# Constant fills for the padding columns, the ones rows and the LoRA bias columns moved from Pool to the Vector engine, with new semaphore waits around them

A Trainium2 kernel in raw Bass, reviewed for correctness before it was run.

## The reference

~~~python
import numpy as np
import jax
import jax.numpy as jnp
def _softmax(x, axis=-1):
    return jax.nn.softmax(x, axis=axis)
def _gelu(x):
    return jax.nn.gelu(x, approximate=True)
def _silu(x):
    return jax.nn.silu(x)
def _sigmoid(x):
    return jax.nn.sigmoid(x)
def _layernorm(x, axis=-1, eps=1e-05):
    m = jnp.mean(x, axis=axis, keepdims=True)
    v = jnp.var(x, axis=axis, keepdims=True)
    return (x - m) / jnp.sqrt(v + eps)
def _scatter_add(tgt, idx, src, axis=0):
    return tgt.at[idx].add(src)
def _segment_sum(src, seg, n):
    return jax.ops.segment_sum(src, seg, n)
kernel_name = 'mk_adaln_ffn_d1_seqx_r4_00b0e8'
def setup_inputs(seed: int=0):
    np.random.seed(seed)
    _w = jnp.asarray
    def _rec_inputs():
        import jax
        import jax.numpy as jnp
        _rk = jax.random.key(seed)
        x = -0.000125 + 0.9999 * jax.random.normal(jax.random.fold_in(_rk, 1), (32, 64, 1024), jnp.float32)
        _lenS = 64 - jax.random.randint(jax.random.fold_in(_rk, 7), (32,), 0, max(1, 64 // 4) + 1, jnp.int32)
        _lenS2 = 64 - jax.random.randint(jax.random.fold_in(_rk, 8), (32,), 0, max(1, 64 // 4) + 1, jnp.int32)
        cond_128 = 0.0061147 + 1.02565 * jax.random.normal(jax.random.fold_in(_rk, 11), (32, 128), jnp.float32)
        fside_S_0 = -0.022604 + 0.987366 * jax.random.normal(jax.random.fold_in(_rk, 12), (64,), jnp.float32)
        return (x, cond_128, fside_S_0)
    x, cond_128, fside_S_0 = _rec_inputs()
    def _L0_cond_setup():
        import jax, jax.numpy as jnp
        import numpy as np
        from jax import lax
        N, C_IN, L = (32, 64, 1024)
        C_OUT, K, GROUPS = (64, 9, 4)
        C_DIM, PAD, STRIDE = (128, 4, 1)
        key = jax.random.key(seed)
        k1, k2, k3, k4, k5 = jax.random.split(key, 5)
        x = jax.random.normal(k1, (N, C_IN, L), dtype=jnp.float32)
        c = jax.random.normal(k2, (N, C_DIM), dtype=jnp.float32)
        weight = jax.random.normal(k3, (C_OUT, C_IN // GROUPS, K), dtype=jnp.float32)
        c_weight = jax.random.normal(k4, (C_OUT, C_DIM), dtype=jnp.float32)
        bias = jax.random.normal(k5, (C_OUT,), dtype=jnp.float32)
        return {'x': x, 'c': c, 'weight': weight, 'c_weight': c_weight, 'bias': bias}
    _L0_cond_all = _L0_cond_setup()
    _L0_cond_in = {k: v for k, v in _L0_cond_all.items() if k in ('weight', 'c_weight')}
    del _L0_cond_all
    def _L0_ffn_setup():
        import jax, jax.numpy as jnp
        import numpy as np
        SCALE = 16.0 / 8.0
        key = jax.random.key(seed)
        ks = jax.random.split(key, 6)
        B, S, IN, OUT, E, R = (4, 512, 1024, 1024, 4, 8)
        x = jax.random.normal(ks[0], (B, S, IN), dtype=jnp.float32)
        W = jax.random.normal(ks[1], (OUT, IN), dtype=jnp.float32) * 0.02
        b = jax.random.normal(ks[2], (OUT,), dtype=jnp.float32) * 0.02
        A = jax.random.normal(ks[3], (E, R, IN), dtype=jnp.float32) * 0.02
        Bm = jax.random.normal(ks[4], (E, OUT, R), dtype=jnp.float32) * 0.02
        Wr = jax.random.normal(ks[5], (E, IN), dtype=jnp.float32) * 0.02
        return {'x': x, 'W': W, 'b': b, 'A': A, 'Bm': Bm, 'Wr': Wr}
    _L0_ffn_all = _L0_ffn_setup()
    _L0_ffn_in = {k: v for k, v in _L0_ffn_all.items() if k in ('W', 'b', 'A', 'Bm', 'Wr')}
    del _L0_ffn_all
    return {'x': x, 'cond_128': cond_128, 'fside_S_0': fside_S_0, 'L0_cond_weight': _L0_cond_in['weight'], 'L0_cond_c_weight': _L0_cond_in['c_weight'], 'L0_ffn_W': _L0_ffn_in['W'], 'L0_ffn_b': _L0_ffn_in['b'], 'L0_ffn_A': _L0_ffn_in['A'], 'L0_ffn_Bm': _L0_ffn_in['Bm'], 'L0_ffn_Wr': _L0_ffn_in['Wr']}
def reference(x, cond_128, fside_S_0, L0_cond_weight, L0_cond_c_weight, L0_ffn_W, L0_ffn_b, L0_ffn_A, L0_ffn_Bm, L0_ffn_Wr):
    import jax
    import jax.numpy as jnp
    def _L0_cond_ref(x, c, weight, c_weight, bias):
        import jax, jax.numpy as jnp
        import numpy as np
        from jax import lax
        N, C_IN, L = (32, 64, 1024)
        C_OUT, K, GROUPS = (64, 9, 4)
        C_DIM, PAD, STRIDE = (128, 4, 1)
        out = lax.conv_general_dilated(x, weight, window_strides=(STRIDE,), padding=[(PAD, PAD)], dimension_numbers=('NCH', 'OIH', 'NCH'), feature_group_count=GROUPS)
        ctx = jnp.einsum('nd,od->no', c, c_weight)
        out = out + ctx[:, :, None] + bias[None, :, None]
        return out
    def _L0_ffn_ref(x, W, b, A, Bm, Wr):
        import jax, jax.numpy as jnp
        import numpy as np
        SCALE = 16.0 / 8.0
        base_out = jnp.einsum('bsi,oi->bso', x, W) + b
        gates = jax.nn.softmax(jnp.einsum('bsi,ei->bse', x, Wr), axis=-1)
        proj_r = jnp.einsum('bsi,eri->bser', x, A)
        lora_out = jnp.einsum('bser,eor->bseo', proj_r, Bm)
        lora_mix = jnp.einsum('bse,bseo->bso', gates * SCALE, lora_out)
        return base_out + lora_mix
    x = x + _L0_ffn_ref(_L0_cond_ref(x, cond_128, L0_cond_weight, L0_cond_c_weight, fside_S_0), L0_ffn_W, L0_ffn_b, L0_ffn_A, L0_ffn_Bm, L0_ffn_Wr)
    return x
_drawn_inputs = setup_inputs
def setup_inputs(seed=0):
    import zlib
    import numpy as np
    out = dict(_drawn_inputs(seed))
    spreads = {}
    factors = {'L0_ffn_b': 30.598}
    for name, (base, spread) in spreads.items():
        noise = np.random.default_rng([zlib.crc32(name.encode()), seed]).standard_normal(out[name].shape)
        drawn = base * np.exp(spread * noise) if base else spread * noise
        out[name] = jnp.asarray(drawn.astype(out[name].dtype))
    for name, factor in factors.items():
        out[name] = (out[name] * factor).astype(out[name].dtype)
    return out
~~~

## The kernel before

This version failed with a data race:

~~~text
RaceCondition: Serialization hazard (Pool instruction with Q7 core 0 writing SBUF partitions 64-79 then Pool instruction with Q7 core 4 writing SBUF partitions 64-79): the earlier instruction is Pool instruction #19 and engine Pool is only synchronized with Pool instructions through #8 when the current instruction issues; two Q7 cores both reading, or both writing, the same 16 SBUF partitions at the same time can corrupt data and hang the Pool engine (seen on trn2 hardware). Make the Pool engine wait for the earlier instruction's completion before it issues the current one.
Earlier instruction:
I-136 :  PL Memset out=[dt.float32@xp_set+66176:[[1032, 64], [129, 8]]] mode=Const constant=0  update:S[edges_ready]++1
Current instruction:
I-137 :  PL Memset out=[dt.float32@mix_parts_set+96:[[128, 128], [1, 32]]] mode=Const constant=0  update:S[pool_step]++1
~~~

~~~python
from contextlib import ExitStack
import concourse.bass as bass
from concourse import mybir
F32 = mybir.dt.float32
F32R = mybir.dt.float32r
ALU = mybir.AluOpType
ACT = mybir.ActivationFunctionType
AX_X = mybir.AxisListType.X
P = 128
BANK = 512
UNROLL = 2
LORA_SCALE = 2.0
def adaln_ffn(nc, x, cond, bias, conv_w, c_weight, W, b, A, Bm, Wr, out):
    N, C, L = x.shape
    C_OUT, CI, K = conv_w.shape
    COND = cond.shape[1]
    M = W.shape[0]
    EXPERTS, RANK = A.shape[0], A.shape[1]
    G = C // CI
    O = C_OUT // G
    R = L // P
    HALF = R // 2
    PAIR = P // C
    TILES = N // PAIR
    ER = EXPERTS * RANK
    HEAD = EXPERTS + ER
    COLS = HEAD + M
    MT = M // P
    SPLIT = 354
    BOUNDS = [0, SPLIT, 2 * SPLIT, COLS]
    NB = len(BOUNDS) - 1
    GN = PAIR * G
    RB = BANK // P
    assert C == C_OUT and K == 2 * HALF + 1 and R * CI == P and R * O == P and PAIR == 2
    assert G * P == BANK and R == 2 * RB and COLS - 2 * SPLIT <= BANK and TILES % UNROLL == 0
    LAST = TILES - UNROLL
    G_HI, G_HI2, G_LO, ONES = 0, ER, 2 * ER, 3 * ER
    x_rows = x.rearrange("n c l -> (n c) l")
    out_rows = out.rearrange("n c l -> (n c) l")
    with ExitStack() as ctx:
        def sb(name, shape, dt=F32):
            return ctx.enter_context(nc.sbuf_tensor(name, shape, dt))
        def sem(name):
            return ctx.enter_context(nc.semaphore(name))
        x_sb = sb("x_sb", [P, 2, L])
        y_sb = sb("y_sb", [P, 2, M])
        xt = sb("xt", [P, GN, R, CI])
        xp = sb("xp", [P, GN, P + 1])
        h32 = sb("h32", [P, R, P])
        h_hi = sb("h_hi", [P, 2, R, P], F32R)
        h_lo = sb("h_lo", [P, 2, R, P], F32R)
        w_hi = sb("w_hi", [P, R, COLS], F32R)
        w_lo = sb("w_lo", [P, R, COLS], F32R)
        w_nat = sb("w_nat", [P, MT, L])
        head_nat = sb("head_nat", [HEAD, L])
        toep = sb("toep", [P, 2, G, R, O])
        band = sb("band", [C_OUT, R, 2 * R, CI])
        conv_nat = sb("conv_nat", [C_OUT, CI * K])
        cond_nat = sb("cond_nat", [N, COND])
        cw_nat = sb("cw_nat", [C_OUT, COND])
        cond_t = sb("cond_t", [COND, N + C_OUT])
        bias_sb = sb("bias_sb", [N, C_OUT])
        shift = sb("shift", [N, C_OUT])
        shift_diag = sb("shift_diag", [N, N, C_OUT])
        shift_all = sb("shift_all", [P, N * C_OUT])
        ident = sb("ident", [P, P])
        ones = sb("ones", [N, P])
        bm_nat = sb("bm_nat", [P, MT, EXPERTS, RANK])
        b_nat = sb("b_nat", [P, MT])
        up_nat = sb("up_nat", [P, MT, P])
        up = sb("up", [P, M], F32R)
        gate = sb("gate", [P, 8])
        gates = sb("gates", [P, EXPERTS])
        mixed = sb("mixed", [P, ER])
        mix_parts = sb("mix_parts", [P, P])
        mix_t = sb("mix_t", [P, P], F32R)
        ps = ctx.enter_context(nc.psum_tensor("ps", [P, 8, BANK], F32))
        SETUP_BANKS = [NB, NB + 1, NB + 2]
        PREP = 2 * NB
        x_loaded = [sem(f"x_loaded{i}") for i in range(2)]
        x_copied = sem("x_copied")
        y_stored = [sem(f"y_stored{i}") for i in range(2)]
        w_loaded = [sem(f"w_loaded{i}") for i in range(MT)]
        conv_loaded = sem("conv_loaded")
        cond_loaded = sem("cond_loaded")
        head_loaded = sem("head_loaded")
        up_loaded = sem("up_loaded")
        ident_ready = sem("ident_ready")
        pool_step = sem("pool_step")
        edges_ready = sem("edges_ready")
        band_ready = sem("band_ready")
        up_parts = sem("up_parts")
        setup_done = sem("setup_done")
        act_took = sem("act_took")
        dve_took = sem("dve_took")
        w_hi_ready = sem("w_hi_ready")
        diag_ready = sem("diag_ready")
        turned = sem("turned")
        xt_ready = sem("xt_ready")
        blocked = sem("blocked")
        xp_ready = sem("xp_ready")
        conv_done = sem("conv_done")
        h_ready = sem("h_ready")
        h_hi_ready = sem("h_hi_ready")
        h_lo_ready = sem("h_lo_ready")
        head_done = sem("head_done")
        max_ready = sem("max_ready")
        exp_ready = sem("exp_ready")
        gate_step = sem("gate_step")
        mix_ready = sem("mix_ready")
        mix_turned = sem("mix_turned")
        mix_t_ready = sem("mix_t_ready")
        y_done = sem("y_done")
        y_ready = sem("y_ready")
        GATE_STEPS = 5
        SETUP = [("toep", 0), ("toep", 1), ("cond", 0), ("ctx", 0)]
        SETUP += [("shift", i) for i in range(N * C_OUT // BANK)]
        SETUP += [("head", 0)]
        SETUP += [("w", (mt, half)) for mt in range(MT) for half in range(2)]
        SETUP += [("up", 0), ("up", 1)]
        BY_ACT = ("toep", "cond", "shift", "up")
        def place(kind, index):
            return SETUP.index((kind, index))
        def setup_bank(k):
            return ps[:, SETUP_BANKS[k % 3], :]
        def taken(eng, k):
            mine = SETUP[k][0] in BY_ACT
            n = sum((kind in BY_ACT) == mine for kind, _ in SETUP[:k + 1])
            eng.wait_ge(act_took if mine else dve_took, n)
        def uses(t, buf, ago=0):
            return (t - buf - ago) * 8 + 16
        W_NEED = [0] + [-(-(BOUNDS[i + 1] - HEAD) // P) for i in range(NB)]
        block = ctx.enter_context(nc.Block())
        @block.sync
        def _(sp):
            def load_x(u, row):
                sp.dma_start(x_sb[:, u, :], x_rows[bass.ds(row, P), :]).then_inc(x_loaded[u], 16)
            sp.dma_start(conv_nat[:], conv_w.rearrange("o c k -> o (c k)")).then_inc(conv_loaded, 16)
            load_x(0, 0)
            for mt in range(MT):
                sp.dma_start(w_nat[:, mt, :], W[mt * P:(mt + 1) * P, :]).then_inc(w_loaded[mt], 16)
            load_x(1, P)
            def store(buf, row):
                sp.dma_start(out_rows[bass.ds(row, P), :], y_sb[:, buf, :]).then_inc(y_stored[buf], 16)
            def slot(t, u):
                sp.wait_ge(x_copied, t + 1)
                load_x(u, (t + 2) * P)
                sp.wait_ge(y_ready, t + 1)
                store(u, t * P)
            with sp.Fori(0, LAST // UNROLL) as pair:
                for u in range(UNROLL):
                    slot(pair * UNROLL + u, u)
            for u in range(UNROLL):
                sp.wait_ge(y_ready, LAST + u + 1)
                store(u, (LAST + u) * P)
            for buf in range(2):
                sp.wait_ge(y_stored[buf], 16 * TILES // 2)
        @block.gpsimd
        def _(pool):
            nc.gpsimd.memset(ident[:], 0.0).then_inc(pool_step, 1)
            pool.wait_ge(pool_step, 1)
            nc.gpsimd.affine_select(out=ident[:], in_=ident[:], compare_op=ALU.not_equal, fill=1.0,
                                    base=0, pattern=[[-1, P]], channel_multiplier=1).then_inc(ident_ready, 1)
            nc.gpsimd.memset(band[:], 0.0).then_inc(pool_step, 1)
            pool.wait_ge(pool_step, 2)
            pool.wait_ge(conv_loaded, 16)
            for r in range(R):
                last = nc.gpsimd.tensor_copy(band[:, r, r:r + K, :],
                                             conv_nat[:].rearrange("p (c k) -> p k c", k=K))
                last.then_inc(band_ready, 1)
            nc.gpsimd.memset(ones[:], 1.0).then_inc(edges_ready, 1)
            nc.gpsimd.memset(xp[0:P // 2, :, 0:1], 0.0).then_inc(edges_ready, 1)
            nc.gpsimd.memset(xp[P // 2:P, :, P:P + 1], 0.0).then_inc(edges_ready, 1)
            nc.gpsimd.memset(mix_parts[:, ONES:P], 0.0).then_inc(pool_step, 1)
            nc.gpsimd.memset(up_nat[:, :, ONES:P], 0.0).then_inc(edges_ready, 1)
            pool.wait_ge(pool_step, 3)
            nc.gpsimd.memset(mix_parts[:, ONES:ONES + 2], 1.0).then_inc(edges_ready, 1)
        @block.tensor
        def _(pe):
            def turn(out_ap, in_ap):
                n = in_ap.shape[0]
                return pe.transpose(out_ap, in_ap, ident[0:n, 0:n])
            def turn_x(u, half):
                bank = ps[:, PREP + half, :]
                src = x_sb[:, u, :].rearrange("p (j r) -> p r j", r=R)
                for i in range(RB):
                    last = turn(bank[:, i * P:(i + 1) * P], src[:, half * RB + i, :])
                last.then_inc(turned, 1)
            def block_x(s):
                for g in range(G):
                    last = turn(ps[:, PREP + s, g * P:(g + 1) * P],
                                xt[:, s * G + g, :, :].rearrange("p r c -> p (r c)"))
                last.then_inc(blocked, 1)
            def convolve(s):
                for g in range(G):
                    for i in range(2):
                        last = pe.matmul(ps[:, PREP + s, g * P:(g + 1) * P], xp[:, s * G + g, i:i + P],
                                         toep[:, i, g, :, :].rearrange("p r o -> p (r o)"),
                                         start=(i == 0), stop=(i == 1))
                last.then_inc(conv_done, 1)
            def product(buf, i, rs):
                a, z = BOUNDS[i], BOUNDS[i + 1]
                acc = ps[:, NB * buf + i, 0:z - a]
                for r in rs:
                    for lhs, rhs in ((h_hi, w_hi), (h_hi, w_lo), (h_lo, w_hi)):
                        last = pe.matmul(acc, lhs[:, buf, r, :], rhs[:, r, a:z],
                                         start=(r == 0 and lhs is h_hi and rhs is w_hi),
                                         stop=(r == R - 1 and lhs is h_lo))
                if rs[-1] == R - 1 and i == 0:
                    last.then_inc(head_done, 1)
            def lora_up(buf, t):
                pe.wait_ge(mix_t_ready, t + 1)
                for i in range(NB):
                    a = max(BOUNDS[i], HEAD)
                    z = BOUNDS[i + 1]
                    pe.matmul(ps[:, NB * buf + i, a - BOUNDS[i]:z - BOUNDS[i]], mix_t[:], up[:, a - HEAD:z - HEAD],
                              start=False, stop=True, skip_group_check=True).then_inc(y_done, 1)
            def setup(k):
                kind, index = SETUP[k]
                bank = setup_bank(k)
                if k >= 3:
                    taken(pe, k - 3)
                if kind == "toep":
                    pe.wait_ge(band_ready, R)
                    for r in range(R):
                        src = band[:, r, index * R:(index + 1) * R, :].rearrange("p l c -> p (l c)")
                        last = turn(bank[:, r * C_OUT:(r + 1) * C_OUT], src)
                elif kind == "cond":
                    pe.wait_ge(cond_loaded, 48)
                    turn(bank[:, 0:N], cond_nat[:])
                    last = turn(bank[:, N:N + C_OUT], cw_nat[:])
                elif kind == "ctx":
                    taken(pe, place("cond", 0))
                    last = pe.matmul(bank[0:N, 0:C_OUT], cond_t[:, 0:N], cond_t[:, N:N + C_OUT],
                                     start=True, stop=True)
                elif kind == "shift":
                    if index == 0:
                        pe.wait_ge(diag_ready, 1)
                        pe.wait_ge(edges_ready, 1)
                    n = BANK // C_OUT
                    last = pe.matmul(bank, ones[:], shift_diag[:, index * n:(index + 1) * n, :]
                                     .rearrange("p n o -> p (n o)"), start=True, stop=True)
                elif kind == "head":
                    pe.wait_ge(head_loaded, 32)
                    src = head_nat[:].rearrange("p (j r) -> p r j", r=R)
                    for r in range(R):
                        last = turn(bank[:, r * HEAD:(r + 1) * HEAD], src[:, r, :])
                elif kind == "w":
                    mt, half = index
                    if half == 0:
                        pe.wait_ge(w_loaded[mt], 16)
                    src = w_nat[:, mt, :].rearrange("p (j r) -> p r j", r=R)
                    for i in range(RB):
                        last = turn(bank[:, i * P:(i + 1) * P], src[:, half * RB + i, :])
                elif kind == "up":
                    if index == 0:
                        pe.wait_ge(up_parts, 5)
                    for i in range(MT // 2):
                        last = turn(bank[:, i * P:(i + 1) * P], up_nat[:, index * MT // 2 + i, :])
                last.then_inc(setup_done, 1)
            pe.wait_ge(ident_ready, 1)
            pe.wait_ge(x_loaded[0], 16)
            turn_x(0, 0)
            turn_x(0, 1)
            setup(place("toep", 0))
            setup(place("toep", 1))
            setup(place("cond", 0))
            pe.wait_ge(xt_ready, 2)
            block_x(0)
            block_x(1)
            setup(place("ctx", 0))
            taken(pe, place("toep", 1))
            for s in range(2):
                pe.wait_ge(xp_ready, s + 1)
                convolve(s)
            for k in range(place("shift", 0), place("w", (0, 0))):
                setup(k)
            def tile(t, u, first=False, last=False):
                buf, nxt = u, 1 - u
                for i in range(NB):
                    for rs in ((0, 1), (2, 3), (4, 5), (6, 7)):
                        step = (i, rs[0])
                        if first and rs[0] == 0:
                            for k in range(place("w", (W_NEED[i], 0)), place("w", (W_NEED[i + 1] - 1, 1)) + 1):
                                setup(k)
                            taken(pe, place("w", (W_NEED[i + 1] - 1, 1)))
                        if step == (0, 0):
                            pe.wait_ge(h_lo_ready, t + 1)
                        product(buf, i, rs)
                        if first and step == (2, 4):
                            setup(place("up", 0))
                            setup(place("up", 1))
                        if step == (2, 4):
                            pe.wait_ge(h_ready, 2 * t + 2)
                            pe.wait_ge(mix_ready, t + 1)
                            if not last:
                                pe.wait_ge(h_ready, 2 * t + 4)
                            turn(ps[:, PREP, 0:P], mix_parts[:]).then_inc(mix_turned, 1)
                        if last:
                            continue
                        if step == (0, 0):
                            pe.wait_ge(x_loaded[nxt], uses(t + 1, nxt))
                            if not first:
                                pe.wait_ge(mix_t_ready, t)
                            turn_x(nxt, 0)
                        if step == (0, 2):
                            pe.wait_ge(h_ready, 2 * t + 2)
                            turn_x(nxt, 1)
                        if step == (0, 6):
                            pe.wait_ge(xt_ready, 2 * t + 4)
                            block_x(0)
                            block_x(1)
                        if step == (1, 2):
                            pe.wait_ge(xp_ready, 2 * t + 3)
                            convolve(0)
                        if step == (1, 6):
                            pe.wait_ge(xp_ready, 2 * t + 4)
                            convolve(1)
                if first:
                    taken(pe, place("up", 1))
                lora_up(buf, t)
            tile(0, 0, first=True)
            tile(1, 1)
            with pe.Fori(1, LAST // UNROLL) as pair:
                for u in range(UNROLL):
                    tile(pair * UNROLL + u, u)
            for u in range(UNROLL):
                tile(LAST + u, u, last=(u == UNROLL - 1))
        @block.scalar
        def _(act):
            act.dma_start(cond_nat[:], cond).then_inc(cond_loaded, 16)
            act.dma_start(cw_nat[:], c_weight).then_inc(cond_loaded, 16)
            act.dma_start(bias_sb[:], bias.rearrange("(a o) -> a o", a=1).broadcast_to([N, C_OUT])).then_inc(cond_loaded, 16)
            act.dma_start(head_nat[0:EXPERTS, :], Wr).then_inc(head_loaded, 16)
            act.dma_start(head_nat[EXPERTS:HEAD, :], A.rearrange("e r l -> (e r) l")).then_inc(head_loaded, 16)
            for e in range(EXPERTS):
                act.dma_start(bm_nat[:, :, e, :], Bm[e].rearrange("(m p) r -> p m r", p=P)).then_inc(up_loaded, 16)
            act.dma_start(b_nat[:], b.rearrange("(m p) -> p m", p=P), allow_slow_non_contiguous=True).then_inc(up_loaded, 16)
            def take_blocks(s, n):
                act.wait_ge(blocked, n)
                src = ps[:, PREP + s, :].rearrange("p (g j) -> p g j", g=G)
                nc.scalar.copy(xp[0:P // 2, s * G:(s + 1) * G, 1:P + 1], src[0:P // 2])
                nc.scalar.copy(xp[P // 2:P, s * G:(s + 1) * G, 0:P], src[P // 2:P]).then_inc(xp_ready, 1)
            def copy_x(t, u):
                act.wait_ge(x_loaded[u], uses(t, u))
                if not isinstance(t, int) or t >= 2:
                    act.wait_ge(y_stored[u], uses(t, u, 2))
                nc.scalar.copy(y_sb[:, u, :], x_sb[:, u, :]).then_inc(x_copied, 1)
            def round_h(buf, t):
                act.wait_ge(h_ready, 2 * t + 2)
                nc.scalar.copy(h_hi[:, buf, :, :], h32[:]).then_inc(h_hi_ready, 1)
            def setup(k):
                kind, index = SETUP[k]
                bank = setup_bank(k)
                act.wait_ge(setup_done, k + 1)
                if kind == "toep":
                    nc.scalar.copy(toep[:, index, :, :, :].rearrange("p g r o -> p r g o"),
                                   bank.rearrange("p (r g o) -> p r g o", r=R, g=G)).then_inc(act_took, 1)
                elif kind == "cond":
                    nc.scalar.copy(cond_t[:], bank[:, 0:N + C_OUT]).then_inc(act_took, 1)
                elif kind == "shift":
                    nc.scalar.copy(shift_all[:, index * BANK:(index + 1) * BANK], bank).then_inc(act_took, 1)
                elif kind == "head":
                    nc.scalar.copy(w_hi[:, :, 0:HEAD],
                                   bank[:, 0:R * HEAD].rearrange("p (r c) -> p r c", r=R)).then_inc(w_hi_ready, 1)
                elif kind == "w":
                    mt, half = index
                    a = HEAD + mt * P
                    nc.scalar.copy(w_hi[:, half * RB:(half + 1) * RB, a:a + P],
                                   bank.rearrange("p (r c) -> p r c", r=RB)).then_inc(w_hi_ready, 1)
                elif kind == "up":
                    nc.scalar.copy(up[:, index * BANK:(index + 1) * BANK], bank).then_inc(act_took, 1)
            setup(place("toep", 0))
            setup(place("toep", 1))
            setup(place("cond", 0))
            take_blocks(0, 1)
            take_blocks(1, 2)
            copy_x(0, 0)
            for k in range(place("shift", 0), place("w", (0, 0))):
                setup(k)
            round_h(0, 0)
            for k in range(place("w", (0, 0)), len(SETUP) - 2):
                setup(k)
            def tile(t, u, first=False, last=False):
                buf = u
                if not last:
                    take_blocks(0, 2 * t + 3)
                    take_blocks(1, 2 * t + 4)
                act.wait_ge(max_ready, t + 1)
                nc.scalar.activation(gate[:, 4:4 + EXPERTS], ps[:, NB * buf, 0:EXPERTS], ACT.Exp,
                                     bias=gate[:, 0:1], accum_out=gate[:, 1:2]).then_inc(exp_ready, 1)
                if not last:
                    round_h(1 - buf, t + 1)
                    copy_x(t + 1, 1 - buf)
                if first:
                    setup(place("up", 0))
                    setup(place("up", 1))
                act.wait_ge(mix_turned, t + 1)
                nc.scalar.copy(mix_t[:], ps[:, PREP, 0:P]).then_inc(mix_t_ready, 1)
            tile(0, 0, first=True)
            tile(1, 1)
            with act.Fori(1, LAST // UNROLL) as pair:
                for u in range(UNROLL):
                    tile(pair * UNROLL + u, u)
            for u in range(UNROLL):
                tile(LAST + u, u, last=(u == UNROLL - 1))
        @block.vector
        def _(dve):
            def take_x(half, n):
                dve.wait_ge(turned, n)
                slot = (half * RB + HALF) % R
                nc.vector.tensor_copy(xt[:, :, slot:slot + RB, :].rearrange("p n r c -> p r n c"),
                                      ps[:, PREP + half, :].rearrange("p (r n c) -> p r n c", r=RB, n=GN)
                                      ).then_inc(xt_ready, 1)
            def take_conv(s, n, t):
                dve.wait_ge(conv_done, n)
                if isinstance(t, int):
                    add = shift_all[:, (t * PAIR + s) * C_OUT:(t * PAIR + s + 1) * C_OUT]
                else:
                    add = shift_all[:, bass.ds(t * (PAIR * C_OUT) + s * C_OUT, C_OUT)]
                add = add.rearrange("p (r g o) -> p r g o", r=1, g=G).broadcast_to([P, R, G, O])
                nc.vector.tensor_tensor(h32[:, :, s * C_OUT:(s + 1) * C_OUT].rearrange("p r (g o) -> p r g o", g=G),
                                        ps[:, PREP + s, :].rearrange("p (g r o) -> p r g o", g=G, r=R),
                                        add, ALU.add).then_inc(h_ready, 1)
            def split_h(buf, t):
                dve.wait_ge(h_hi_ready, t + 1)
                nc.vector.tensor_tensor(h_lo[:, buf, :, :], h32[:], h_hi[:, buf, :, :].bitcast(F32),
                                        ALU.subtract).then_inc(h_lo_ready, 1)
            def setup(k):
                kind, index = SETUP[k]
                bank = setup_bank(k)
                if kind == "ctx":
                    dve.wait_ge(setup_done, k + 1)
                    nc.vector.tensor_tensor(shift[:], bank[0:N, 0:C_OUT], bias_sb[:], ALU.add).then_inc(dve_took, 1)
                    dve.wait_ge(dve_took, 1)
                    dve.wait_ge(ident_ready, 1)
                    nc.vector.tensor_tensor(
                        shift_diag[:],
                        shift[:].rearrange("p (n o) -> p n o", n=1).broadcast_to([N, N, C_OUT]),
                        ident[0:N, 0:N].rearrange("p (n o) -> p n o", o=1).broadcast_to([N, N, C_OUT]),
                        ALU.mult).then_inc(diag_ready, 1)
                elif kind == "head":
                    dve.wait_ge(w_hi_ready, 1)
                    nc.vector.tensor_tensor(w_lo[:, :, 0:HEAD], bank[:, 0:R * HEAD].rearrange("p (r c) -> p r c", r=R),
                                            w_hi[:, :, 0:HEAD].bitcast(F32), ALU.subtract).then_inc(dve_took, 1)
                elif kind == "w":
                    mt, half = index
                    a = HEAD + mt * P
                    dve.wait_ge(w_hi_ready, 2 + 2 * mt + half)
                    rs = slice(half * RB, (half + 1) * RB)
                    nc.vector.tensor_tensor(w_lo[:, rs, a:a + P], bank.rearrange("p (r c) -> p r c", r=RB),
                                            w_hi[:, rs, a:a + P].bitcast(F32), ALU.subtract).then_inc(dve_took, 1)
            def up_columns():
                bm = bm_nat[:].rearrange("p m e r -> p m (e r)")
                bb = b_nat[:].rearrange("p (m a) -> p m a", a=1)
                dve.wait_ge(up_loaded, 16 * (EXPERTS + 1))
                dve.wait_ge(edges_ready, 5)
                nc.vector.tensor_copy(up_nat[:, :, G_HI:G_HI + ER].bitcast(F32R), bm).then_inc(up_parts, 1)
                nc.vector.tensor_copy(up_nat[:, :, G_LO:G_LO + ER].bitcast(F32R), bm).then_inc(up_parts, 1)
                nc.vector.tensor_copy(up_nat[:, :, ONES:ONES + 1].bitcast(F32R), bb).then_inc(up_parts, 1)
                dve.wait_ge(up_parts, 3)
                nc.vector.tensor_tensor(up_nat[:, :, G_HI2:G_HI2 + ER], bm, up_nat[:, :, G_HI:G_HI + ER],
                                        ALU.subtract).then_inc(up_parts, 1)
                nc.vector.tensor_tensor(up_nat[:, :, ONES + 1:ONES + 2], bb, up_nat[:, :, ONES:ONES + 1],
                                        ALU.subtract).then_inc(up_parts, 1)
            take_x(0, 1)
            take_x(1, 2)
            setup(place("ctx", 0))
            dve.wait_ge(act_took, 3 + N * C_OUT // BANK)
            take_conv(0, 1, 0)
            take_conv(1, 2, 0)
            setup(place("head", 0))
            split_h(0, 0)
            for k in range(place("w", (0, 0)), len(SETUP) - 2):
                setup(k)
            up_columns()
            def gating(buf, t):
                logits = ps[:, NB * buf, 0:EXPERTS]
                down = ps[:, NB * buf, EXPERTS:HEAD].rearrange("p (e r) -> p e r", e=EXPERTS)
                base = t * GATE_STEPS
                dve.wait_ge(head_done, t + 1)
                nc.vector.tensor_reduce(gate[:, 0:1], logits, AX_X, ALU.max, negate=True).then_inc(max_ready, 1)
                dve.wait_ge(exp_ready, t + 1)
                nc.vector.reciprocal(gate[:, 2:3], gate[:, 1:2]).then_inc(gate_step, 1)
                dve.wait_ge(gate_step, base + 1)
                nc.vector.tensor_scalar(gates[:], gate[:, 4:4 + EXPERTS], gate[:, 2:3], LORA_SCALE,
                                        ALU.mult, ALU.mult).then_inc(gate_step, 1)
                dve.wait_ge(gate_step, base + 2)
                nc.vector.tensor_tensor(mixed[:].rearrange("p (e r) -> p e r", e=EXPERTS), down,
                                        gates[:].rearrange("p (e r) -> p e r", r=1)
                                        .broadcast_to([P, EXPERTS, RANK]), ALU.mult).then_inc(gate_step, 1)
                dve.wait_ge(gate_step, base + 3)
                nc.vector.tensor_copy(mix_parts[:, G_HI:G_HI + ER].bitcast(F32R), mixed[:]).then_inc(gate_step, 1)
                nc.vector.tensor_copy(mix_parts[:, G_HI2:G_HI2 + ER].bitcast(F32R), mixed[:]).then_inc(gate_step, 1)
                dve.wait_ge(gate_step, base + 5)
                nc.vector.tensor_tensor(mix_parts[:, G_LO:G_LO + ER], mixed[:], mix_parts[:, G_HI:G_HI + ER],
                                        ALU.subtract).then_inc(mix_ready, 1)
            def finish(t, u):
                buf = u
                dve.wait_ge(x_copied, t + 1)
                for i in range(NB):
                    a, z = max(BOUNDS[i], HEAD), BOUNDS[i + 1]
                    dve.wait_ge(y_done, NB * t + i + 1)
                    last = nc.vector.tensor_tensor(y_sb[:, buf, a - HEAD:z - HEAD],
                                                   ps[:, NB * buf + i, a - BOUNDS[i]:z - BOUNDS[i]],
                                                   y_sb[:, buf, a - HEAD:z - HEAD], ALU.add)
                last.then_inc(y_ready, 1)
            def tile(t, u, last=False):
                buf = u
                if not last:
                    take_x(0, 2 * t + 3)
                    take_x(1, 2 * t + 4)
                    take_conv(0, 2 * t + 3, t + 1)
                gating(buf, t)
                if not last:
                    take_conv(1, 2 * t + 4, t + 1)
                    split_h(1 - buf, t + 1)
                finish(t, u)
            tile(0, 0)
            tile(1, 1)
            with dve.Fori(1, LAST // UNROLL) as pair:
                for u in range(UNROLL):
                    tile(pair * UNROLL + u, u)
            for u in range(UNROLL):
                tile(LAST + u, u, last=(u == UNROLL - 1))
_INS = ['x', 'cond_128', 'fside_S_0', 'L0_cond_weight', 'L0_cond_c_weight', 'L0_ffn_W', 'L0_ffn_b',
        'L0_ffn_A', 'L0_ffn_Bm', 'L0_ffn_Wr']
_OUTS = [((32, 64, 1024), 'float32')]
def kernel(**inputs):
    import numpy as _np
    import concourse.bacc as _bacc
    from concourse import mybir as _mybir
    from concourse.bass_utils import run_bass_kernel_spmd as _run
    nc = _bacc.Bacc("TRN2", target_bir_lowering=False, num_devices=1)
    arrays, args = {}, []
    for name in _INS:
        a = _np.ascontiguousarray(inputs[name])
        arrays[f"in_{name}_dram"] = a
        args.append(nc.dram_tensor(f"in_{name}_dram", a.shape, _mybir.dt.from_np(a.dtype), kind="ExternalInput").ap())
    for i, (shape, dtype) in enumerate(_OUTS):
        dt = _mybir.dt.from_np(_np.dtype(dtype))
        args.append(nc.dram_tensor(f"out_{i}_dram", shape, dt, kind="ExternalOutput").ap())
    adaln_ffn(nc, *args)
    r = _run(nc, [arrays], core_ids=[0])
    got = tuple(r.results[0][f"out_{i}_dram"] for i in range(len(_OUTS)))
    return got[0]
~~~

## The change

The change gives the constant fills of `xp`, `ones`, `mix_parts` and `up_nat` to the Vector engine, so that Pool only builds `ident` and `band` and no longer runs fills that map different Q7 cores onto the same partitions. `edges_ready` now counts the two `xp` edges and `ones`, and a new semaphore `fill_step` counts the fills of `mix_parts` and `up_nat`. TensorE waits for both edges before the first convolution and for `ones` before the shift broadcast. The rest of the pipelined convolution, router, LoRA and dense product stays as it was.

~~~diff
--- before.py
+++ after.py
@@ -86,10 +86,11 @@
         head_loaded = sem("head_loaded")
         up_loaded = sem("up_loaded")
         ident_ready = sem("ident_ready")
         pool_step = sem("pool_step")
+        band_ready = sem("band_ready")
         edges_ready = sem("edges_ready")
-        band_ready = sem("band_ready")
+        fill_step = sem("fill_step")
         up_parts = sem("up_parts")
         setup_done = sem("setup_done")
         act_took = sem("act_took")
         dve_took = sem("dve_took")
@@ -167,15 +168,8 @@
             for r in range(R):
                 last = nc.gpsimd.tensor_copy(band[:, r, r:r + K, :],
                                              conv_nat[:].rearrange("p (c k) -> p k c", k=K))
                 last.then_inc(band_ready, 1)
-            nc.gpsimd.memset(ones[:], 1.0).then_inc(edges_ready, 1)
-            nc.gpsimd.memset(xp[0:P // 2, :, 0:1], 0.0).then_inc(edges_ready, 1)
-            nc.gpsimd.memset(xp[P // 2:P, :, P:P + 1], 0.0).then_inc(edges_ready, 1)
-            nc.gpsimd.memset(mix_parts[:, ONES:P], 0.0).then_inc(pool_step, 1)
-            nc.gpsimd.memset(up_nat[:, :, ONES:P], 0.0).then_inc(edges_ready, 1)
-            pool.wait_ge(pool_step, 3)
-            nc.gpsimd.memset(mix_parts[:, ONES:ONES + 2], 1.0).then_inc(edges_ready, 1)
         @block.tensor
         def _(pe):
             def turn(out_ap, in_ap):
                 n = in_ap.shape[0]
@@ -235,9 +229,9 @@
                                      start=True, stop=True)
                 elif kind == "shift":
                     if index == 0:
                         pe.wait_ge(diag_ready, 1)
-                        pe.wait_ge(edges_ready, 1)
+                        pe.wait_ge(edges_ready, 3)
                     n = BANK // C_OUT
                     last = pe.matmul(bank, ones[:], shift_diag[:, index * n:(index + 1) * n, :]
                                      .rearrange("p n o -> p (n o)"), start=True, stop=True)
                 elif kind == "head":
@@ -269,8 +263,9 @@
             block_x(0)
             block_x(1)
             setup(place("ctx", 0))
             taken(pe, place("toep", 1))
+            pe.wait_ge(edges_ready, 2)
             for s in range(2):
                 pe.wait_ge(xp_ready, s + 1)
                 convolve(s)
             for k in range(place("shift", 0), place("w", (0, 0))):
@@ -453,17 +448,24 @@
             def up_columns():
                 bm = bm_nat[:].rearrange("p m e r -> p m (e r)")
                 bb = b_nat[:].rearrange("p (m a) -> p m a", a=1)
                 dve.wait_ge(up_loaded, 16 * (EXPERTS + 1))
-                dve.wait_ge(edges_ready, 5)
+                dve.wait_ge(fill_step, 3)
                 nc.vector.tensor_copy(up_nat[:, :, G_HI:G_HI + ER].bitcast(F32R), bm).then_inc(up_parts, 1)
                 nc.vector.tensor_copy(up_nat[:, :, G_LO:G_LO + ER].bitcast(F32R), bm).then_inc(up_parts, 1)
                 nc.vector.tensor_copy(up_nat[:, :, ONES:ONES + 1].bitcast(F32R), bb).then_inc(up_parts, 1)
                 dve.wait_ge(up_parts, 3)
                 nc.vector.tensor_tensor(up_nat[:, :, G_HI2:G_HI2 + ER], bm, up_nat[:, :, G_HI:G_HI + ER],
                                         ALU.subtract).then_inc(up_parts, 1)
                 nc.vector.tensor_tensor(up_nat[:, :, ONES + 1:ONES + 2], bb, up_nat[:, :, ONES:ONES + 1],
                                         ALU.subtract).then_inc(up_parts, 1)
+            nc.vector.memset(xp[0:P // 2, :, 0:1], 0.0).then_inc(edges_ready, 1)
+            nc.vector.memset(xp[P // 2:P, :, P:P + 1], 0.0).then_inc(edges_ready, 1)
+            nc.vector.memset(ones[:], 1.0).then_inc(edges_ready, 1)
+            nc.vector.memset(mix_parts[:, ONES:P], 0.0).then_inc(fill_step, 1)
+            nc.vector.memset(up_nat[:, :, ONES:P], 0.0).then_inc(fill_step, 1)
+            dve.wait_ge(fill_step, 1)
+            nc.vector.memset(mix_parts[:, ONES:ONES + 2], 1.0).then_inc(fill_step, 1)
             take_x(0, 1)
             take_x(1, 2)
             setup(place("ctx", 0))
             dve.wait_ge(act_took, 3 + N * C_OUT // BANK)
~~~

## The check

The check is the build for the chip, then a run in the instruction-level simulator with its race detector on. The run must end, and the outputs must be finite and agree with the reference within bounds. The ways it can end:

A. it passes
B. a data race: two accesses to the same memory (SBUF, PSUM or DRAM) that nothing orders, a PSUM bank conflict among them
C. a semaphore race: a wait that different increments can meet, or an increment or clear that is not ordered with a wait and can change what the wait sees
D. deadlock or hang: instructions wait on each other for ever, whether the build finds the cycle, the simulator stops, or the run times out
E. NaN or inf turns up in an output or on the way
F. wrong values: finite, but they differ from the reference by more than the check allows
G. a read of memory that was never written or still holds another tile's data, or an access out of bounds
H. the build refuses the kernel: no space, an operand or instruction that the hardware rules do not allow, or a check of the builder such as low-precision accumulation
I. the chip stops the program with an error

## The review, before the run

**Pool.** What remains is the `ident` memset and select, the `band` memset and eight copies. All start at partition 0, so core k stays on its own 16 partitions. `pool_step` reaches 2 and is waited on at 1 and 2. The reported hazard is gone.

**The moved fills.**
- `xp` edges: Vector writes columns 0 (low half) and 128 (high half). ScalarE writes 1:129 and 0:128, so the bytes are disjoint. TensorE reads after `pe.wait_ge(edges_ready, 2)`. Safe.
- `ones`: third increment, read after `pe.wait_ge(edges_ready, 3)`. Safe.
- `mix_parts`: zeros, then ones in two columns after `dve.wait_ge(fill_step, 1)`. Vector completes in order, so the first increment belongs to the first fill. TensorE reads it behind `mix_ready`, which follows Vector's `fill_step` wait of 3.
- `up_nat`: `dve.wait_ge(fill_step, 3)` covers its fill before the column writes. Columns 0:98 are then written and 98:128 stay zero.
- The fills wait only on each other, so they cannot block the start.

**Setup banks.** The order is toep (k=0,1), cond 2, ctx 3, shift 4–7, head 8, w 9–24, up 25–26, rotating over banks 3–5. Each reuse waits `taken(pe, k - 3)`. For head and w, Vector reads after ScalarE via `w_hi_ready`, so `dve_took` covers both readers. Vector's `act_took` wait is 3 + 4 = 7, which matches. Banks 6 and 7 are rewritten only after `xt_ready`, `xp_ready`, `h_lo_ready`, `h_ready` or `mix_t_ready`. No conflict found.

**DMA.** `x_loaded[u]` and `y_stored[u]` each have one transfer in flight. `load_x` over `x_sb` follows `x_copied`, which follows `blocked`, hence the turns. The final store count is 8 × 16 = 128 per buffer.

**Progress through tile 0: least trust.** The w setups are spread over TensorE's column blocks. With bounds 0, 354, 708, 1060 and HEAD 36, `W_NEED` is [0, 3, 6, 8].

1. At `i == 0`, TensorE runs w for mt 0, 1, 2 (k = 9..14). `setup_done` is then 15.
2. Still in `i == 0`, step (0, 6) executes `pe.wait_ge(xt_ready, 2 * t + 4)`, which is 4 for t = 0. The setup for mt 3 (k = 15) is issued only at step (1, 0), after this wait.
3. Vector has raised `xt_ready` twice, from the two opening `take_x` calls. Increments 3 and 4 come from `take_x` inside Vector's `tile(0, 0)`. Before that call Vector runs `for k in range(place("w", (0, 0)), len(SETUP) - 2): setup(k)`, all sixteen w pieces, and then `up_columns()`.
4. Vector's piece (3, 0) waits `w_hi_ready` at 2 + 2·3 + 0 = 8. Head plus six pieces have given 7.
5. ScalarE raises the eighth only after `act.wait_ge(setup_done, k + 1)` with k = 15, so 16. Only TensorE can raise that, and it is stopped at step (0, 6).

TensorE waits for Vector, Vector for ScalarE, and ScalarE for TensorE. No other code raises any of the three semaphores, and timing cannot break the cycle. SP meanwhile waits on `y_ready`. The previous version had the same order, but its run stopped at the Pool hazard, which may have come before this point.

**Can something fail earlier?** Everything before step (0, 6) was followed. `ident` is behind `ident_ready`, `band` behind `band_ready` 8, `shift` behind `dve_took`, `shift_all` behind `act_took` 7, `h32`/`h_hi`/`h_lo` behind their own semaphores. The i = 0 product reads w columns 0:354, and 0:420 are written. The next x tile is behind `x_loaded[1]` at 16. No unordered access or unwritten read was found. Splitting into high and low float32r parts looks numerically sound, but no output is reached.

The build risk is small, since the diff adds only float32 memsets on Vector and one semaphore.

Chances: A 3%, B 4%, C 1%, D 88%, E 1%, F 1%, G 1%, H 1%, I 0%.

Forecast: D

## The result

The version deadlocked.

~~~text
DeadlockException: Deadlock detected!
simulate(): machine quiescent with 43 timeline(s) still parked — deadlock:
  core 0 I-1084: parked on SemWait { wait: SyncWait { sync_type: semaphore, id: 123, ant_name: Some("setup_done"), wait_mode: sem_ge_imm, wait_value: Some(16), wait_reg: None }, receive_overhead_ns: 8 }
  core 0 I-1086: parked on DeviceAcquire { device: Engine { engine: Activation, component: WAIT_STAGE }, role: OTHER, parts: DeviceParts { mask: 65535, mode: 0 } }
  core 0 I-1088: parked on DeviceAcquire { device: Engine { engine: Activation, component: WAIT_STAGE }, role: OTHER, parts: DeviceParts { mask: 65535, mode: 0 } }
  core 0 I-1090: parked on DeviceAcquire { device: Engine { engine: Activation, component: WAIT_STAGE }, role: OTHER, parts: DeviceParts { mask: 65535, mode: 0 } }
  core 0 I-1092: parked on DeviceAcquire { device: Engine { engine: Activation, component: WAIT_STAGE }, role: OTHER, parts: DeviceParts { mask: 65535, mode: 0 } }
  core 0 I-1094: parked on DeviceAcquire { device: Engine { engine: Activation, component: WAIT_STAGE }, role: OTHER, parts: DeviceParts { mask: 65535, mode: 0 } }
  core 0 I-1096: parked on DeviceAcquire { device: Engine { engine: Activation, component: WAIT_STAGE }, role: OTHER, parts: DeviceParts { mask: 65535, mode: 0 } }
  core 0 I-1098: parked on DeviceAcquire { device: Engine { engine: Activation, component: WAIT_STAGE }, role: OTHER, parts: DeviceParts { mask: 65535, mode: 0 } }
  core 0 I-1100: parked on DeviceAcquire { device: Engine { engine: Activation, component: WAIT_STAGE }, role: OTHER, parts: DeviceParts { mask: 65535, mode: 0 } }
  core 0 I-1107: parked on DeviceAcquire { device: Engine { engine: Activation, component: ISSUE_QUEUE }, role: OTHER, parts: DeviceParts { mask: 65535, mode: 0 } }
  core 0 I-1270: parked on SemWait { wait: SyncWait { sync_type: semaphore, id: 126, ant_name: Some("w_hi_ready"), wait_mode: sem_ge_imm, wait_value: Some(8), wait_reg: None }, receive_overhead_ns: 7 }
  core 0 I-1272: parked on DeviceAcquire { device: Engine { engine: DVE, component: WAIT_STAGE }, role: OTHER, parts: DeviceParts { mask: 65535, mode: 0 } }
  core 0 I-1274: parked on DeviceAcquire { device: Engine { engine: DVE, component: WAIT_STAGE }, role: OTHER, parts: DeviceParts { mask: 65535, mode: 0 } }
  core 0 I-1276: parked on DeviceAcquire { device: Engine { engine: DVE, component: WAIT_STAGE }, role: OTHER, parts: DeviceParts { mask: 65535, mode: 0 } }
  core 0 I-1278: parked on DeviceAcquire {
~~~

## The repair

A later version passed the same check. Against the failing version:

~~~diff
--- before.py
+++ after.py
@@ -131,6 +131,8 @@
         def uses(t, buf, ago=0):
             return (t - buf - ago) * 8 + 16
         W_NEED = [0] + [-(-(BOUNDS[i + 1] - HEAD) // P) for i in range(NB)]
+        def w_groups(i):
+            return range(place("w", (W_NEED[i], 0)), place("w", (W_NEED[i + 1] - 1, 1)) + 1)
         block = ctx.enter_context(nc.Block())
         @block.sync
         def _(sp):
@@ -276,9 +278,9 @@
                     for rs in ((0, 1), (2, 3), (4, 5), (6, 7)):
                         step = (i, rs[0])
                         if first and rs[0] == 0:
-                            for k in range(place("w", (W_NEED[i], 0)), place("w", (W_NEED[i + 1] - 1, 1)) + 1):
+                            for k in w_groups(i):
                                 setup(k)
-                            taken(pe, place("w", (W_NEED[i + 1] - 1, 1)))
+                            taken(pe, w_groups(i)[-1])
                         if step == (0, 0):
                             pe.wait_ge(h_lo_ready, t + 1)
                         product(buf, i, rs)
@@ -374,13 +376,16 @@
             for k in range(place("shift", 0), place("w", (0, 0))):
                 setup(k)
             round_h(0, 0)
-            for k in range(place("w", (0, 0)), len(SETUP) - 2):
+            for k in w_groups(0):
                 setup(k)
             def tile(t, u, first=False, last=False):
                 buf = u
                 if not last:
                     take_blocks(0, 2 * t + 3)
                     take_blocks(1, 2 * t + 4)
+                if first:
+                    for k in w_groups(1):
+                        setup(k)
                 act.wait_ge(max_ready, t + 1)
                 nc.scalar.activation(gate[:, 4:4 + EXPERTS], ps[:, NB * buf, 0:EXPERTS], ACT.Exp,
                                      bias=gate[:, 0:1], accum_out=gate[:, 1:2]).then_inc(exp_ready, 1)
@@ -388,6 +393,8 @@
                     round_h(1 - buf, t + 1)
                     copy_x(t + 1, 1 - buf)
                 if first:
+                    for k in w_groups(2):
+                        setup(k)
                     setup(place("up", 0))
                     setup(place("up", 1))
                 act.wait_ge(mix_turned, t + 1)
@@ -473,9 +480,8 @@
             take_conv(1, 2, 0)
             setup(place("head", 0))
             split_h(0, 0)
-            for k in range(place("w", (0, 0)), len(SETUP) - 2):
+            for k in w_groups(0):
                 setup(k)
-            up_columns()
             def gating(buf, t):
                 logits = ps[:, NB * buf, 0:EXPERTS]
                 down = ps[:, NB * buf, EXPERTS:HEAD].rearrange("p (e r) -> p e r", e=EXPERTS)
@@ -507,18 +513,26 @@
                                                    ps[:, NB * buf + i, a - BOUNDS[i]:z - BOUNDS[i]],
                                                    y_sb[:, buf, a - HEAD:z - HEAD], ALU.add)
                 last.then_inc(y_ready, 1)
-            def tile(t, u, last=False):
+            def tile(t, u, first=False, last=False):
                 buf = u
                 if not last:
                     take_x(0, 2 * t + 3)
                     take_x(1, 2 * t + 4)
+                if first:
+                    for k in w_groups(1):
+                        setup(k)
+                if not last:
                     take_conv(0, 2 * t + 3, t + 1)
                 gating(buf, t)
                 if not last:
                     take_conv(1, 2 * t + 4, t + 1)
                     split_h(1 - buf, t + 1)
+                if first:
+                    for k in w_groups(2):
+                        setup(k)
+                    up_columns()
                 finish(t, u)
-            tile(0, 0)
+            tile(0, 0, first=True)
             tile(1, 1)
             with dve.Fori(1, LAST // UNROLL) as pair:
                 for u in range(UNROLL):
~~~

## Which parts matter

Each of these was run through the same check:

- only the part of the repair at lines 134 to 134 (from `block = ctx.enter_context(nc.Block())`) of the failing version: deadlocked, as before
- only the part of the repair at lines 510 to 510 (from `def tile(t, u, last=False):`) of the failing version: deadlocked, as before
- the repair without its part at lines 279 to 377 (from `for k in range(place("w", (W_NEED[i], 0)), place("w", (W_NEED[i + 1] -`) of the failing version: deadlocked, as before
- the repair without its part at lines 384 to 384 (from `act.wait_ge(max_ready, t + 1)`) of the failing version: deadlocked, as before
- the repair without its part at lines 391 to 478 (from `setup(place("up", 0))`) of the failing version: deadlocked, as before
- the repair without its part at lines 515 to 521 (from `take_conv(0, 2 * t + 3, t + 1)`) of the failing version: deadlocked, as before

## Why

The fault is a cycle among TensorE, which is in tile 0, and ScalarE and the Vector engine, which are still in their loops before it. The lines that close it are older than the change under review, which moved fills and the semaphores and waits around them.

TensorE spreads the w setups over its column blocks. With `W_NEED` = [0, 3, 6, 8], block i = 0 issues k = 9..14, block 1 issues 15..20 and block 2 issues 21..24. ScalarE and Vector each take all sixteen pieces before their own `tile(0, ...)`, in `for k in range(place("w", (0, 0)), len(SETUP) - 2):`.

Code order on each engine:

- TensorE: setups 9..14, then `pe.wait_ge(xt_ready, 2 * t + 4)` at step (0, 6), value 4, and only then setup 15 at step (1, 0).
- ScalarE: the whole w loop, then `take_blocks` in tile 0.
- Vector: two `take_x` calls, giving `xt_ready` 2, then the whole w loop and `up_columns()`. The `take_x` calls that give 3 and 4 come after that.

After k = 14, `setup_done` is 15 and `w_hi_ready` is 7 (head plus six pieces). ScalarE's next wait is `setup_done` >= 16, for k = 15. Vector's next wait is `w_hi_ready` >= 8. These are the two semaphore waits in the message. TensorE holds the sixteenth `setup_done` behind its `xt_ready` wait, Vector holds `xt_ready` 4 behind its w loop, and ScalarE holds the eighth `w_hi_ready` behind `setup_done`. The printed message is cut off before any TensorE wait, so that side of the cycle rests on the code.

The repair cuts both loops along the groups TensorE issues. Vector takes `w_groups(0)`, then `take_x` raises `xt_ready` to 4, then takes `w_groups(1)` before `take_conv`, and `w_groups(2)` after `split_h`. ScalarE takes `w_groups(0)`, `take_blocks`, `w_groups(1)`, the exponential and `round_h`, then `w_groups(2)`. The waits keep their strength and only their place moves, so this is a cure.

The runs show that each of the four parts left out is needed, though some of them join several edits that were not tried apart:

- Without lines 279 to 377, ScalarE keeps its full loop. By the code, Vector now lets TensorE pass (0, 6), but TensorE then waits for `xp_ready` 3 at (1, 2). ScalarE raises it in `take_blocks`, after a loop that waits for `setup_done` 22, and TensorE issues k = 21 only at (2, 0). This is a second cycle, behind the first.
- Without 384, ScalarE skips group 1 and reaches `max_ready`. Vector raises that in `gating`, after group 1, where it waits for `w_hi_ready` 8.
- Without 391 to 478, Vector's full loop returns. TensorE again waits for `xt_ready` 4 and Vector for `w_hi_ready` 8, while ScalarE, past its group 0, now waits in `take_blocks` for `blocked` 3, which TensorE raises only after its `xt_ready` wait.
- Without 515 to 521, Vector never takes group 1. TensorE's setup 18 waits for `dve_took` 9 and Vector has given 8.

All four runs deadlocked. Where each one stopped is counted from the code, since their messages are not printed.

Lines 134 and 510 alone change nothing. The edits inside TensorE's loop give the same range under a new name. Moving `up_columns()` is probably not needed to break the cycle: it waits only for loads, fills and its own parts. A version with it left early was not run. Whether the previous version would have hung was not seen; it has the same loops, but its run stopped at the Pool hazard.

## On a chip

The same hang would be expected on a chip: each engine runs its own instruction stream and synchronises only through semaphores, and the three waits can never be met in any timing. This rests on the code and on the Trainium skill, "Debugging Trainium Hangs", which lists an unsatisfiable set of semaphore waits as a cause of kernel hangs; no chip run is shown.

## The review in hindsight

The review was right, and it named both waits the tool later printed, `setup_done` at 16 and `w_hi_ready` at 8. The deciding step was to lay `W_NEED` = [0, 3, 6, 8] against the other engines' loops. That showed TensorE issuing only k = 9..14 before "step (0, 6) executes `pe.wait_ge(xt_ready, 2 * t + 4)`", while Vector's matching `take_x` stands after all sixteen pieces. It did this although the diff touches none of those lines.

One real gap: it stopped at the first cycle. ScalarE's loop also stands before `take_blocks`, which raises the `xp_ready` 3 that TensorE needs at step (1, 2), before setup 21. A repair of Vector's order alone would have met that second cycle, and the run without lines 279 to 377 still deadlocked.

## What to carry to other kernels

When one engine interleaves one-time setup work with the steps of its first tile, the engines that consume that setup must take it in an order that the producer's waits allow. For each group, write down the waits the producer passes before issuing it, and check that no consumer puts the increments for those waits after that group. After one cycle is found, keep walking: here the run without the repair's ScalarE loop split still deadlocked, by the code on a second cycle. A checker may stop at its first complaint, as the earlier run here stopped at the race, so after a race is cured, trace the whole program again and not only the changed lines.
